# Gate-logit summation moved from an fp32 matmul to a split fp16 pair (part_hi / part_lo) for the first six batches

A Trainium2 kernel in raw Bass, reviewed for correctness before it was run.

## The reference

~~~python
import numpy as np
import jax
import jax.numpy as jnp
def _softmax(x, axis=-1):
    return jax.nn.softmax(x, axis=axis)
def _gelu(x):
    return jax.nn.gelu(x, approximate=True)
def _silu(x):
    return jax.nn.silu(x)
def _sigmoid(x):
    return jax.nn.sigmoid(x)
def _layernorm(x, axis=-1, eps=1e-05):
    m = jnp.mean(x, axis=axis, keepdims=True)
    v = jnp.var(x, axis=axis, keepdims=True)
    return (x - m) / jnp.sqrt(v + eps)
def _scatter_add(tgt, idx, src, axis=0):
    return tgt.at[idx].add(src)
def _segment_sum(src, seg, n):
    return jax.ops.segment_sum(src, seg, n)
kernel_name = 'mk_flamingo_gated_d1_seqx_r2_72094f'
def setup_inputs(seed: int=0):
    np.random.seed(seed)
    _w = jnp.asarray
    def _rec_inputs():
        import jax
        import jax.numpy as jnp
        _rk = jax.random.key(seed)
        x = -0.0002928 + 1 * jax.random.normal(jax.random.fold_in(_rk, 1), (8, 512, 512), jnp.float32)
        _lenS = 512 - jax.random.randint(jax.random.fold_in(_rk, 7), (8,), 0, max(1, 512 // 4) + 1, jnp.int32)
        _lenS2 = 120 - jax.random.randint(jax.random.fold_in(_rk, 8), (8,), 0, max(1, 120 // 4) + 1, jnp.int32)
        _ctx_1024P = jax.random.normal(jax.random.fold_in(_rk, 11), (8, 16, 512), jnp.float32)
        _ctx_1024c = jax.random.dirichlet(jax.random.fold_in(_rk, 511), 0.3 * jnp.ones((16,), jnp.float32), (8, 120))
        _ctx_1024t = jnp.einsum('bsk,bkd->bsd', _ctx_1024c, _ctx_1024P)
        _ctx_1024t = _ctx_1024t * jax.lax.rsqrt(jnp.mean(jnp.square(_ctx_1024t)) + 1e-12) * 0.953939
        ctx_1024 = -1.39393e-06 + 0.999914 * (_ctx_1024t + 0.3 * jax.random.normal(jax.random.fold_in(_rk, 611), (8, 120, 512), jnp.float32))
        _g = jax.random.normal(jax.random.fold_in(_rk, 9001), (2, 1), jnp.float32)
        _g = jnp.sign(_g) * jnp.maximum(jnp.abs(_g), 1.0) + (_g == 0) * 1.0
        g_xattn = _g[0]
        g_ffn = _g[1]
        return (x, ctx_1024, g_xattn, g_ffn)
    x, ctx_1024, g_xattn, g_ffn = _rec_inputs()
    def _L0_xattn_setup():
        import jax, jax.numpy as jnp
        import numpy as np
        D = 512
        H = 16
        E = 8
        DK = D // H
        B, S = (2, 1024)
        key = jax.random.key(seed)
        ks = jax.random.split(key, 16)
        sc = 1.0 / np.sqrt(D)
        inp = {'query': jax.random.normal(ks[0], (B, S, D), jnp.float32), 'key': jax.random.normal(ks[1], (B, S, D), jnp.float32), 'value': jax.random.normal(ks[2], (B, S, D), jnp.float32), 'Wq': jax.random.normal(ks[3], (D, D), jnp.float32) * sc, 'bq': jax.random.normal(ks[4], (D,), jnp.float32) * sc, 'Wk': jax.random.normal(ks[5], (D, D), jnp.float32) * sc, 'bk': jax.random.normal(ks[6], (D,), jnp.float32) * sc, 'Wv': jax.random.normal(ks[7], (D, D), jnp.float32) * sc, 'bv': jax.random.normal(ks[8], (D,), jnp.float32) * sc, 'We': jax.random.normal(ks[9], (E, D, D), jnp.float32) * sc, 'be': jax.random.normal(ks[10], (E, D), jnp.float32) * sc, 'Wo': jax.random.normal(ks[11], (D, D), jnp.float32) * sc, 'bo': jax.random.normal(ks[12], (D,), jnp.float32) * sc}
        return inp
    _L0_xattn_all = _L0_xattn_setup()
    _L0_xattn_in = {k: v for k, v in _L0_xattn_all.items() if k in ('Wq', 'bq', 'Wk', 'bk', 'Wv', 'bv', 'We', 'be', 'Wo', 'bo')}
    del _L0_xattn_all
    def _L0_ffn_setup():
        import jax, jax.numpy as jnp
        import numpy as np
        EXPERT_NUM = 8
        CAPACITY = 100
        key = jax.random.key(seed)
        k1, k2, k3 = jax.random.split(key, 3)
        B, S, H, E = (8, 1024, 512, EXPERT_NUM)
        x = jax.random.normal(k1, (B, S, H), dtype=jnp.float32)
        w_gate = jax.random.normal(k2, (H, E), dtype=jnp.float32) * 0.02
        w_expert = jax.random.normal(k3, (H, H), dtype=jnp.float32) * 0.02
        b_expert = jnp.zeros((H,), dtype=jnp.float32)
        return {'x': x, 'w_gate': w_gate, 'w_expert': w_expert, 'b_expert': b_expert}
    _L0_ffn_all = _L0_ffn_setup()
    _L0_ffn_in = {k: v for k, v in _L0_ffn_all.items() if k in ('w_gate', 'w_expert', 'b_expert')}
    del _L0_ffn_all
    return {'x': x, 'ctx_1024': ctx_1024, 'g_xattn': g_xattn, 'g_ffn': g_ffn, 'L0_xattn_Wq': _L0_xattn_in['Wq'], 'L0_xattn_bq': _L0_xattn_in['bq'], 'L0_xattn_Wk': _L0_xattn_in['Wk'], 'L0_xattn_bk': _L0_xattn_in['bk'], 'L0_xattn_Wv': _L0_xattn_in['Wv'], 'L0_xattn_bv': _L0_xattn_in['bv'], 'L0_xattn_We': _L0_xattn_in['We'], 'L0_xattn_be': _L0_xattn_in['be'], 'L0_xattn_Wo': _L0_xattn_in['Wo'], 'L0_xattn_bo': _L0_xattn_in['bo'], 'L0_ffn_w_gate': _L0_ffn_in['w_gate'], 'L0_ffn_w_expert': _L0_ffn_in['w_expert'], 'L0_ffn_b_expert': _L0_ffn_in['b_expert']}
def reference(x, ctx_1024, g_xattn, g_ffn, L0_xattn_Wq, L0_xattn_bq, L0_xattn_Wk, L0_xattn_bk, L0_xattn_Wv, L0_xattn_bv, L0_xattn_We, L0_xattn_be, L0_xattn_Wo, L0_xattn_bo, L0_ffn_w_gate, L0_ffn_w_expert, L0_ffn_b_expert):
    import jax
    import jax.numpy as jnp
    def _L0_xattn_ref(query, key, value, Wq, bq, Wk, bk, Wv, bv, We, be, Wo, bo):
        import jax, jax.numpy as jnp
        import numpy as np
        D = 512
        H = 16
        E = 8
        DK = D // H
        B, S = (2, 1024)
        b = query.shape[0]
        Q = (query @ Wq.T + bq).reshape(b, -1, H, DK).transpose(0, 2, 1, 3)
        K = (key @ Wk.T + bk).reshape(b, -1, H, DK).transpose(0, 2, 1, 3)
        V = (value @ Wv.T + bv).reshape(b, -1, H, DK).transpose(0, 2, 1, 3)
        scores = jnp.einsum('bhqd,bhkd->bhqk', Q, K) / jnp.sqrt(jnp.asarray(DK, Q.dtype))
        attn = jax.nn.softmax(scores, axis=-1)
        out = jnp.einsum('bhqk,bhkd->bhqd', attn, V)
        out = out.transpose(0, 2, 1, 3).reshape(b, -1, D)
        expert = jnp.einsum('bsd,eod->ebso', out, We) + be[:, None, None, :]
        expert = expert.mean(axis=0)
        return expert @ Wo.T + bo
    def _L0_ffn_ref(x, w_gate, w_expert, b_expert):
        import jax, jax.numpy as jnp
        import numpy as np
        EXPERT_NUM = 8
        CAPACITY = 100
        B, S, H = x.shape
        E, C = (EXPERT_NUM, CAPACITY)
        hs = x.reshape(-1, H)
        logits = hs @ w_gate
        probs = jax.nn.softmax(logits, axis=1)
        best = jnp.argmax(probs, axis=1)
        mask = jax.nn.one_hot(best, E, dtype=jnp.int32)
        gate = jnp.sum(probs * mask.astype(probs.dtype), axis=1)
        locations = jnp.cumsum(mask, axis=0) - 1
        mask = mask * (locations < C).astype(jnp.int32)
        loc_sum = jnp.sum(locations * mask, axis=1)
        new_gates = gate[:, None] * mask.astype(probs.dtype)
        loc_oh = jax.nn.one_hot(loc_sum, C, dtype=probs.dtype)
        combine = new_gates[:, :, None] * loc_oh[:, None, :]
        dispatch = (combine != 0).astype(hs.dtype)
        dispatched = jnp.einsum('tec,th->ech', dispatch, hs).reshape(E * C, H)
        expert_out = dispatched @ w_expert + b_expert
        combined = combine.reshape(-1, E * C) @ expert_out
        return combined.reshape(B, S, H)
    x = x + jnp.tanh(g_xattn[0]) * _L0_xattn_ref(_layernorm(x, axis=-1), ctx_1024, ctx_1024, L0_xattn_Wq, L0_xattn_bq, L0_xattn_Wk, L0_xattn_bk, L0_xattn_Wv, L0_xattn_bv, L0_xattn_We, L0_xattn_be, L0_xattn_Wo, L0_xattn_bo)
    x = x + jnp.tanh(g_ffn[0]) * _L0_ffn_ref(_layernorm(x, axis=-1), L0_ffn_w_gate, L0_ffn_w_expert, L0_ffn_b_expert)
    return x
_drawn_inputs = setup_inputs
def setup_inputs(seed=0):
    import zlib
    import numpy as np
    out = dict(_drawn_inputs(seed))
    spreads = {'L0_ffn_b_expert': (0.0, 0.8)}
    factors = {'L0_xattn_bq': 8.0,
     'L0_xattn_bk': 8.0,
     'L0_xattn_bv': 4.709,
     'L0_xattn_be': 4.279,
     'L0_ffn_w_gate': 3.606}
    for name, (base, spread) in spreads.items():
        noise = np.random.default_rng([zlib.crc32(name.encode()), seed]).standard_normal(out[name].shape)
        drawn = base * np.exp(spread * noise) if base else spread * noise
        out[name] = jnp.asarray(drawn.astype(out[name].dtype))
    for name, factor in factors.items():
        out[name] = (out[name] * factor).astype(out[name].dtype)
    return out
~~~

## The kernel before

This version passed the check below.

Parts that the change does not touch are left out, as marked.

~~~python
from contextlib import ExitStack
import concourse.bass as bass
from concourse import mybir
F32 = mybir.dt.float32
F32R = mybir.dt.float32r
F16 = mybir.dt.float16
BF16 = mybir.dt.bfloat16
U32 = mybir.dt.uint32
ALU = mybir.AluOpType
ACT = mybir.ActivationFunctionType
AX = mybir.AxisListType
P = 128
B, S, D = 8, 512, 512
SK = 120
H, DK = 16, 32
NE = 8
CAP = 100
NT = S // P
NK = D // P
HJ = P // DK
HALF = B // 2
SH = S // 2
QK_SCALE = 16.0
V_SCALE = 16.0
ATTN_SCALE = 4.0
RDEN_SCALE = 64.0
MIX_SCALE = 64.0
FFN_SCALE = 64.0
GATE_SCALE = 64.0
SUM_SCALE = 16.0
OUT_SCALE = 64.0
BIAS_SCALE = 16.0
SHIFT_UNIT = 1024.0
EPS = 1e-5
NX = 4
STACK = 3 * DK + 1
NW = 8
CT = (B * SK + P - 1) // P
WARM_FIRST, WARM_UNITS = 6, 7
TABLE_SCALE = 64.0
ACT_STACKS = ((2, 0), (2, 1))
STACK_DMAS = 3 * HJ - len(ACT_STACKS)
FAR = 1.0e6
def build(nc, x, ctx, g_xattn, g_ffn, Wq, bq, Wk, bk, Wv, bv, We, be, Wo, bo, w_gate, w_expert, b_expert, out):
    assert x.shape == (B, S, D) and ctx.shape == (B, SK, D) and H * DK == D
    ctx_flat = ctx.rearrange("b s d -> (b s) d")
    x_rows = x.rearrange("b (t p) d -> b p t d", p=P)
    out_rows = out.rearrange("b (t p) d -> b p t d", p=P)
    x_flat = x.rearrange("b s d -> (b s) d")
    out_flat = out.rearrange("b s d -> (b s) d")
    k_scratch = nc.dram_tensor("k_scratch", (B, 3 * DK, HJ, NK * SK), F16, kind="Internal").ap()
    with ExitStack() as st:
        def sb(name, shape, dt):
            return st.enter_context(nc.sbuf_tensor(name, shape, dt))
        def sem(name):
            return st.enter_context(nc.semaphore(name))
# ... lines 57 to 61 left out
        with nc.sbuf_tensor("wkT_hi", [P, NK, D], F16) as wkT_hi, nc.sbuf_tensor("wkT_lo", [P, NK, D], F16) as wkT_lo:
# ... lines 63 to 70 left out
        head_sel = sb("head_sel", [P, 2, NK, P], F16)
        gate_sum = sb("gate_sum", [P, 2 * NE], F32)
        low_row = sb("low_row", [P, 1], F32)
        hi_sign = sb("hi_sign", [P, 1], F32)
        wg = sb("wg", [P, NK, NE], F32)
        wg_over = sb("wg_over", [P, NE], F32)
        bv_bc = sb("bv_bc", [SK, D], F32)
        ctx_last = sb("ctx_last", [P, 2, NK, SK], F16)
        wgc = sb("wgc", [P, NK, DK], F32)
        wog = sb("wog", [P, NK, DK], F32)
        cb_col = sb("cb_col", [P, 1], F32)
        route_hi = sb("route_hi", [P, 2, NK, DK], F16)
        route_both = sb("route_both", [P, 2, NK, DK], F16)
        part_x = sb("part_x", [P, 2, S], F32)
        partT = sb("partT", [P, S], F32)
        pos_half = sb("pos_half", [P, NT], F32)
        std1 = sb("std1", [P, 3, NT], F32)
        bias_rows = sb("bias_rows", [3 * NK, P], F32)
        bias_cols = sb("bias_cols", [P, 3 * NK], F32)
        bias_unit = sb("bias_unit", [P, 3 * NK], F32)
        gates = sb("gates", [1, 2], F32)
        tanh_g = sb("tanh_g", [P, 2], F32)
        mix_scale = sb("mix_scale", [P, 1], F32)
        gate_scale = sb("gate_scale", [P, 1], F32)
        be_col = sb("be_col", [P, NK], F32)
        be_hi = sb("be_hi", [P, NK], F16)
        be_lo = sb("be_lo", [P, NK], F16)
        neg_half = sb("neg_half", [P, NT], F32)
        ones_col = sb("ones_col", [P, 1], F32)
        place_iota = sb("place_iota", [P, CAP], F32)
        tile_iota = sb("tile_iota", [P, NT], F32)
# ... lines 102 to 112 left out
        with ExitStack() as pro:
            def pb(name, shape, dt):
                return pro.enter_context(nc.sbuf_tensor(name, shape, dt))
# ... lines 116 to 178 left out
        ps = st.enter_context(nc.psum_tensor("ps", [P, 8, 512], F32))
# ... lines 180 to 240 left out
        s_rs2 = sem("s_rs2")
        s_x2n = sem("s_x2n")
        s_x2t = [[sem(f"s_x2t{part}{pair}") for part in ("h", "l")] for pair in range(2)]
        s_rowt = [[sem(f"s_rowt{part}{pair}") for part in ("h", "l")] for pair in range(2)]
        s_route = sem("s_route")
        s_sd1 = sem("s_sd1")
        s_mg = sem("s_mg")
        s_mgh = sem("s_mgh")
        s_mgl = sem("s_mgl")
        s_den = sem("s_den")
        s_gt = sem("s_gt")
        s_px = sem("s_px")
        s_pxe = sem("s_pxe")
        s_pat = sem("s_pat")
        s_pte = sem("s_pte")
        s_lg = sem("s_lg")
        s_lraw = sem("s_lraw")
        s_lsub = sem("s_lsub")
        s_lexp = sem("s_lexp")
        s_g = sem("s_g")
        s_ch = sem("s_ch")
        s_pl = sem("s_pl")
        s_plr = sem("s_plr")
        s_en = sem("s_en")
        s_tb = sem("s_tb")
        s_tab = sem("s_tab")
        s_row = sem("s_row")
        s_clr = sem("s_clr")
        s_warm = sem("s_warm")
        s_bex = sem("s_bex")
        s_rb = sem("s_rb")
# ... lines 272 to 274 left out
        s_welo = sem("s_welo")
        s_ga = [sem(f"s_ga{e}") for e in range(NE)]
        s_txn = sem("s_txn")
        s_tt = sem("s_tt")
        s_thi = sem("s_thi")
        s_tlo = sem("s_tlo")
        s_tmm = sem("s_tmm")
        s_to = sem("s_to")
        s_sca = sem("s_sca")
        s_x2h = sem("s_x2h")
        s_x2l = sem("s_x2l")
        s_lm = sem("s_lm")
        s_lc = sem("s_lc")
        s_lo = sem("s_lo")
        s_ls = sem("s_ls")
        SET, SETV, N_CONST = 15, 19, 3
        wg_rows = part_x[0:NK, :, :].rearrange("k a s -> k (a s)").rearrange("k (p e) -> k p e", e=NE)
        units, made, late = [], {}, []
        def unit(name, pe, needs=(), act=None, dve=None):
            n_act = sum(u["act"] is not None for u in units) + (act is not None)
            n_dve = sum(u["dve"] is not None for u in units) + (dve is not None)
            done = ([(s_pa, n_act)] if act else []) + ([(s_pv, n_dve)] if dve else [])
            i = len(units)
            if late:
                bank = (4, 7, 6, 4, 7, 6)[i - late[0]]
                before = next(u["done"] for u in reversed(units) if u["bank_no"] == bank)
            else:
                bank, before = i % 8, units[i - 8]["done"] if i >= 8 else []
            units.append(dict(pe=pe, needs=list(needs), free=before, bank=ps[:, bank, :], bank_no=bank,
                              act=act, dve=dve, done=done))
            made[name] = done
        def needs_of(*names):
            return [w for n in names for w in made[n]]
        def copy_evac(i, dst, view):
            if i % 2 == 0:
                return dict(act=lambda e, b: e.activation(dst, view(b), ACT.Copy))
            return dict(dve=lambda e, b: e.tensor_copy(dst, view(b)))
        def pair_evac(hi, lo, view, scale):
            return dict(act=lambda e, b: e.activation(hi, view(b), ACT.Copy, scale=scale),
                        dve=lambda e, b: e.scalar_tensor_tensor(out=lo, in0=view(b), scalar=scale,
# ... lines 315 to 332 left out
        def ctx_unit(t):
            n = ctx_tile(t).stop - t * P
            unit(("ctxT", t), turn(lambda i: ctx_raw[0:n, t, i * P:(i + 1) * P], NK, n, P),
                 consts + [(s_ctx[t], 16)],
                 **pair_evac(ctxT_hi[:, :, ctx_tile(t)], ctxT_lo[:, :, ctx_tile(t)],
                             lambda b: b[:, 0:NK * n].rearrange("p (k s) -> p k s", k=NK), 1.0))
        def weight_units(name, whole=None, pair=None, scale=1.0):
            for i in range(NK):
                pe = turn(lambda k, i=i: slots[slot_of[name]][:, i, k * P:(k + 1) * P], NK, P, P)
# ... lines 342 to 347 left out
                unit((name, i), pe, consts + [(s_wt[name][i], 16)], **evac)
        def products3(e, out_, a, b, low_waits=None):
            steps = [(k, pa, pb_) for k in range(NK) for pa, pb_ in ((0, 0), (0, 1), (1, 0))]
            if low_waits:
# ... lines 352 to 522 left out
        N_FIRST = len(units)
        FIRST_ACT = sum(u["act"] is not None for u in units)
        FIRST_DVE = sum(u["dve"] is not None for u in units)
        Q_BANK_DONE = next(u["done"] for u in reversed(units) if u["bank_no"] == 7)
# ... lines 527 to 530 left out
        N_LATE = len(units) - N_FIRST
        N_ACT = sum(u["act"] is not None for u in units)
        N_DVE = sum(u["dve"] is not None for u in units)
# ... lines 534 to 536 left out
        CTX_TURNED = 1 + max(i for i, u in enumerate(units) if u["done"] == made[("ctxT", CT - 1)])
# ... lines 538 to 679 left out
        def _(e):
            def mm(out_, a, b, start=True, stop=True, **kw):
                return e.matmul(out_, a, b, start=start, stop=stop, **kw)
            def prepare(_, i):
# ... lines 684 to 698 left out
            for i in range(N_FIRST):
                prepare(0, i)
                if i < WARM_UNITS:
                    warm(g1_b, 2)
            e.wait_ge(s_set, SET)
            def parts3(bank, a_hi, a_lo, b_hi, b_lo, hi_wait=None, lo_wait=None, steps_of=slice(None)):
                steps = [(a_hi(k), b(k), hi_wait, k) for k in range(NK) for b in (b_hi, b_lo)]
# ... lines 706 to 711 left out
            def scores(b, g):
                if g == 0:
                    e.wait_ge(s_setv, SETV - 2)
                    e.wait_ge(s_set, SET + 2)
                    e.wait_ge(s_rq, 16 * STACK_DMAS * (b + 1))
                    e.wait_ge(s_rsk, len(ACT_STACKS) * (b + 1))
# ... lines 718 to 769 left out
                e.wait_ge(s_xtl, 16 * b)
                if ok(b - 2):
                    e.wait_ge(s_x1, 4 * (b - 1))
                if b == 0:
                    e.wait_ge(s_route, 3)
                elif b == 1:
                    e.wait_ge(s_qhi, 4)
                    e.wait_ge(s_qlo, 4)
                route2(g0_b, 0, xnT_hi, xnT_lo).then_inc(s_px, 1)
            def route_attn(b, _):
                e.wait_ge(s_ahi, 4 * b + 4)
                e.wait_ge(s_alo, 4 * b + 4)
                e.wait_ge(s_at, 4 * b + 4)
                route2(num_b, 1, attn_hi, attn_lo).then_inc(s_pat, 1)
            def logits(b, _):
                e.wait_ge(s_pte, b + 1)
                for t in range(NT):
                    ins = mm(num_b[:, t * 2 * NE:(t + 1) * 2 * NE], partT[:, t * P:(t + 1) * P], gate_sum[:, :])
                ins.then_inc(s_lg, 1)
            def q_steps(b, g, steps_of):
                col = slice(g * P, (g + 1) * P)
                return parts3(pair_b[g % 2], lambda k: wqT_hi[:, k, col], lambda k: wqT_lo[:, k, col],
                              lambda k: xnT_hi[:, k, :], lambda k: xnT_lo[:, k, :], steps_of=steps_of)
            def q_begin(b, g):
                if g == 0:
                    if b == 0:
                        for s_, n in needs_of(*[("wqT", k) for k in range(NK)], *[("x", t) for t in range(NT)]) + Q_BANK_DONE:
                            e.wait_ge(s_, n)
                    e.wait_ge(s_xth, 16 * b)
                    e.wait_ge(s_xtl, 16 * b)
                    if ok(b - 2):
# ... lines 801 to 830 left out
            def spread_rden(b, g):
# ... lines 832 to 838 left out
                mm(bank[:, 0:SH], head_sel[:, 0, g, :], rden_both[:, :])
                mm(bank[:, SH:S], head_sel[:, 1, g, :], rden_both[:, :]).then_inc(s_bc, 1)
            def mix_steps(b, t, steps_of):
                tok = slice(t * P, (t + 1) * P)
# ... lines 843 to 869 left out
            def places(b, _):
# ... lines 871 to 882 left out
                mm(bank, ones_bf[:, :], base_cnt[:, b % 2, :, :].rearrange("p t e -> p (t e)"),
                   start=False).then_inc(s_pl, 1)
            def table_words(words):
                cols = slice(words.start * NE, words.stop * NE)
# ... lines 887 to 993 left out
        def _(e):
            def act(out_, in_, func=ACT.Copy, **kw):
                return e.activation(out_, in_, func, **kw)
            for i, b_ in enumerate((bq, bk, bo)):
# ... lines 998 to 1016 left out
            def first_rows():
                e.wait_ge(*made["gates"][0])
                act(mix_scale[:, :], tanh_g[:, 0:1], scale=MIX_SCALE / (NE * SUM_SCALE * OUT_SCALE)).then_inc(s_tanh, 1)
                act(gate_scale[:, :], tanh_g[:, 0:1], scale=MIX_SCALE / NE).then_inc(s_tanh, 1)
                e.wait_ge(s_tanh, 2)
                e.wait_ge(s_pt, CTX_TURNED)
# ... lines 1023 to 1034 left out
            def sum_high(_, __):
                e.wait_ge(s_ws, NE - 1)
                act(sum_hi[:, :, :], w_sum[:, :, :], scale=SUM_SCALE).then_inc(s_sumh, 1)
            def rden_high(b, _):
                e.wait_ge(s_rec, b + 1)
                e.wait_ge(s_bc, 4 * b)
                act(rden_hi[:, :], rden[:, :], scale=hi_sign[:, 0:1]).then_inc(s_rhi, 1)
            def shift_row(b, _):
                e.wait_ge(s_mt, b + 1)
                e.wait_ge(s_rsh, 16 * b)
                act(shift[:, :], den_b[0:H, :], scale=1.0 / SHIFT_UNIT).then_inc(s_sh, 1)
                if b == B - 1:
                    e.wait_ge(s_sh, B)
# ... lines 1048 to 1050 left out
            def attn_high(b, g):
# ... lines 1052 to 1054 left out
                act(attn_hi[:, g, :], attn[:, g, :]).then_inc(s_ahi, 1)
            def exp(b, g):
                if b == 0 and g == 0:
                    e.wait_ge(s_ws, NE - 1)
                e.wait_ge(s_sc, 4 * b + g + 1)
                e.wait_ge(s_val, max(0, 4 * b + g - 1))
                act(probs[:, g % 2, :, :], quad[0:SK, :, :], ACT.Exp,
                    scale=1.0 / (QK_SCALE * QK_SCALE * float(DK) ** 0.5)).then_inc(s_ex, 1)
            def q_high(b, g):
                e.wait_ge(s_q, 4 * b + g + 1)
                e.wait_ge(s_rq, 16 * STACK_DMAS * b)
                e.wait_ge(s_ms, 4 * b)
                act(q_hi[:, g, :], pair_b[g % 2], ACT.Identity, bias=bias_cols[:, g:g + 1]).then_inc(s_qhi, 1)
            def stack_q(b, i):
                part, j = ACT_STACKS[i]
                e.wait_ge(s_qhi, 4 * b + 4)
                e.wait_ge(s_sc, 4 * b)
                act(q_stack[part * DK:(part + 1) * DK, j, :, :],
                    q_hi[j * DK:(j + 1) * DK, :, :]).then_inc(s_rsk, 1)
            def value_out(b, g):
                e.wait_ge(s_val, 4 * b + g + 1)
                e.wait_ge(s_ahi, 4 * b)
                e.wait_ge(s_alo, 4 * b)
                act(attn[:, g, :], value_bank(b, g), scale=1.0 / RDEN_SCALE).then_inc(s_num, 1)
            def route_x_out(b, _):
                e.wait_ge(s_px, b + 1)
                e.wait_ge(s_pte, max(0, b - 1))
                act(part_x[:, b % 2, :], g0_b).then_inc(s_pxe, 1)
            def gate_exp(b, _):
                e.wait_ge(s_lsub, b + 1)
                act(l_exp[:, :, :], l_sub[:, :, :], ACT.Exp).then_inc(s_lexp, 1)
            def expert_high(b, _):
                if b == B - 1:
                    e.wait_ge(s_we, 16)
                    e.wait_ge(s_q, 4 * B)
                    act(wqT_hi[:, :, :], xb[:, B % NX, :, :], scale=FFN_SCALE).then_inc(s_wehi, 1)
            def gate_mix_high(b, _):
                if b == 0:
                    e.wait_ge(s_mg, 1)
                    for part in (route_hi, route_both):
                        act(part[:, 1, :, NE:2 * NE],
                            g0_b[:, 0:NK * NE].rearrange("p (k e) -> p k e", k=NK),
                            scale=ATTN_SCALE * MIX_SCALE).then_inc(s_mgh, 1)
            def row_norm(_, x_):
                e.wait_ge(s_ga[x_], 16)
# ... lines 1100 to 1118 left out
                e.wait_ge(s_sc, 4 * B)
                act(x2_parts[0][:, t, :], xn[:, t, :]).then_inc(s_x2h, 1)
            late_unit = lambda i: (prepare, 1, N_FIRST + i)
            run([-1], [
                (q_high, 1, 0), (route_x_out, 1, 0), (q_high, 1, 1), (sum_high, 1, 0), (q_high, 1, 2), (q_high, 1, 3),
                (stack_q, 1, 0),
                (stack_q, 1, 1), late_unit(1), (x_hi, 2, 0), (x_hi, 2, 1), (shift_row, 1, 0), late_unit(2),
                (x_hi, 2, 2), (x_hi, 2, 3), late_unit(3), (exp, 1, 0), late_unit(4), late_unit(5),
            ])
            run(range(0, B - 2), [
                (exp, 0, 1), (value_out, 0, 0), (exp, 0, 2), (x_hi, 2, 0), (value_out, 0, 1), (x_hi, 2, 1),
                (route_x_out, 1, 0), (x_hi, 2, 2), (exp, 0, 3), (gate_mix_high, 0, 0), (q_high, 1, 0), (x_hi, 2, 3),
                (value_out, 0, 2), (value_out, 0, 3), (gate_exp, -1, 0),
                (rden_high, 0, 0), (q_high, 1, 1), (attn_high, 0, 0), (q_high, 1, 2), (attn_high, 0, 1),
                (attn_high, 0, 2), (attn_high, 0, 3), (q_high, 1, 3),
                (stack_q, 1, 0), (stack_q, 1, 1), (shift_row, 1, 0), (exp, 1, 0),
            ])
            run([B - 2], [
                (exp, 0, 1), (value_out, 0, 0), (exp, 0, 2), (value_out, 0, 1),
                (route_x_out, 1, 0), (gate_exp, -1, 0), (exp, 0, 3), (q_high, 1, 0),
                (value_out, 0, 2), (value_out, 0, 3),
                (rden_high, 0, 0), (q_high, 1, 1), (attn_high, 0, 0), (q_high, 1, 2), (attn_high, 0, 1),
                (attn_high, 0, 2), (attn_high, 0, 3), (q_high, 1, 3),
                (stack_q, 1, 0), (stack_q, 1, 1), (expert_high, 1, 0), (shift_row, 1, 0), (exp, 1, 0),
            ])
            run([B - 1], [
                (exp, 0, 1), (value_out, 0, 0), (gate_exp, -1, 0), (exp, 0, 2), (value_out, 0, 1),
                (exp, 0, 3), (row_norm, 0, 0), (value_out, 0, 2), (row_high, 0, 0), (value_out, 0, 3),
                (row_norm, 0, 1), (rden_high, 0, 0), (row_high, 0, 1), (row_norm, 0, 2), (attn_high, 0, 0),
                (attn_high, 0, 1), (row_norm, 0, 3), (row_high, 0, 2), (attn_high, 0, 2), (attn_high, 0, 3),
                (row_high, 0, 3), (row_norm, 0, 4), (row_high, 0, 4),
# ... lines 1150 to 1153 left out
        def _(e):
            e.memset(wgc[:, :, :], 0.0).then_inc(s_setv, 1)
            e.memset(den_sel[:, :], 0.0).then_inc(s_setv, 1)
            e.wait_ge(s_setv, 2)
            for h in range(2):
                first = h * (NK * DK + DK // 2)
                e.memset(den_sel[:, first:first + NK * (DK + 1)].rearrange("p (g c) -> p g c", g=NK)[:, :, 0:DK // 2:NK],
                         1.0 / (ATTN_SCALE * RDEN_SCALE)).then_inc(s_setv, 1)
            e.wait_ge(s_set, 3)
            for h in range(2):
                row_of = ident[:, :].rearrange("p (j h c g) -> p h c g j", h=2, c=NK, g=NK)
                e.tensor_tensor(head_sel[:, h, :, :].rearrange("p g (j d) -> p g j d", d=DK),
                                row_of[:, h, 0, :, :].unsqueeze(3).to_broadcast([P, NK, HJ, DK]),
                                row_of[:, h, 1, :, :].unsqueeze(3).to_broadcast([P, NK, HJ, DK]),
                                ALU.add).then_inc(s_setv, 1)
            e.tensor_reduce(low_row[:, :], ident[:, :].rearrange("p (m o g) -> p o m g", o=2, g=NK)[:, 1, :, :],
                            AX.XY, ALU.add).then_inc(s_setv, 1)
            e.wait_ge(s_setv, 7)
            e.tensor_scalar(hi_sign[:, :], low_row[:, :], 2.0, -1.0, ALU.mult, ALU.add).then_inc(s_setv, 1)
            e.tensor_reduce(gate_sum[:, :], ident[:, :].rearrange("p (k h c) -> p c k h", k=NK, h=2),
                            AX.XY, ALU.add).then_inc(s_setv, 1)
            e.wait_ge(s_setv, 9)
            for half, unit_of in enumerate((1.0 / GATE_SCALE, 1.0 / (ATTN_SCALE * MIX_SCALE))):
                cols = slice(half * NE, (half + 1) * NE)
                e.tensor_scalar(gate_sum[:, cols], gate_sum[:, cols], unit_of, None, ALU.mult).then_inc(s_setv, 1)
            for part in (route_hi, route_both):
                e.memset(part[:, :, :, :], 0.0).then_inc(s_setv, 1)
            e.memset(cb_col[:, :], 0.0).then_inc(s_setv, 1)
            e.memset(wog[:, :, :], 0.0).then_inc(s_setv, 1)
            e.memset(bias_unit[:, 0:2 * NK], QK_SCALE).then_inc(s_setv, 1)
            e.memset(bias_unit[:, 2 * NK:3 * NK], 1.0).then_inc(s_setv, 1)
            e.wait_ge(s_setv, SETV - 2)
            def stats1(b, t):
                e.wait_ge(s_x[b % NX], 16 * (b // NX + 1))
                if b:
                    e.wait_ge(s_mv1, 4 * b)
                e.bn_stats(bn_raw[:, 0, t, :], xb[:, b % NX, t, :]).then_inc(s_bn1, 1)
            def moments1(b, _):
                for t in range(NT):
                    e.wait_ge(s_bn1, 4 * b + t + 1)
                    e.bn_aggr(mv[:, b % 2, t, :], bn_raw[:, 0, t, :]).then_inc(s_mv1, 1)
            def prepare(_, i):
                u = units[i]
                if u["dve"] is not None:
                    e.wait_ge(s_pt, i + 1)
                    if u["act"] is not None:
                        e.wait_ge(*u["done"][0])
                    u["dve"](e, u["bank"]).then_inc(s_pv, 1)
            def normalise1(b, t):
# ... lines 1203 to 1206 left out
                e.tensor_scalar(xn[:, t, :], xb[:, b % NX, t, :], mv[:, b % 2, t, 0:1], rstd[:, b % 2, t:t + 1],
                                ALU.subtract, ALU.mult).then_inc(s_xn, 1)
            def x_lo(b, t):
                e.wait_ge(s_xhi, 4 * (b - 1) + t + 1)
                e.wait_ge(s_xtl, 16 * (b - 1))
                e.tensor_tensor(xn_lo[:, :, t, :], xn[:, t, :].rearrange("p (k s) -> p k s", k=NK),
                                xn_hi[:, :, t, :], ALU.subtract).then_inc(s_xlo, 1)
            for i in range(N_FIRST):
                prepare(0, i)
                if units[i]["done"] == made["wg_mean"]:
# ... lines 1217 to 1221 left out
                    e.scalar_tensor_tensor(out=route_both[:, 0, :, 2 * NE:3 * NE], in0=wgc[:, :, NE:2 * NE], scalar=GATE_SCALE,
                                           in1=route_hi[:, 0, :, 0:NE], op0=ALU.mult,
                                           op1=ALU.subtract).then_inc(s_route, 1)
                if units[i]["done"] == made[("k", 1, 1)]:
                    for t in range(NT):
# ... lines 1227 to 1233 left out
            def sum_low(_, k):
                e.wait_ge(s_sumh, 1)
                cols = slice(k * P, (k + 1) * P)
                e.scalar_tensor_tensor(out=sum_lo[:, :, cols], in0=w_sum[:, :, cols], scalar=SUM_SCALE,
                                       in1=sum_hi[:, :, cols], op0=ALU.mult, op1=ALU.subtract).then_inc(s_suml, 1)
            def scale_bias(_, __):
                e.wait_ge(*made["gates"][0])
                e.wait_ge(*made["mix_bias"][0])
                e.wait_ge(*made["cb"][0])
                e.tensor_scalar(mix_bias[:, :], mix_bias[:, :], tanh_g[:, 0:1], None, ALU.mult).then_inc(s_setv, 1)
                e.tensor_scalar(cb_col[0:2 * NE, :], cb_col[0:2 * NE, :], tanh_g[0:2 * NE, 0:1], ATTN_SCALE * MIX_SCALE,
                                ALU.mult, ALU.mult).then_inc(s_setv, 1)
            def reciprocal(b, _):
                e.wait_ge(s_den, b + 1)
# ... lines 1248 to 1250 left out
            def rden_low(b, _):
                e.wait_ge(s_rhi, b + 1)
                e.wait_ge(s_rec, b + 1)
                e.scalar_tensor_tensor(out=rden_both[:, :], in0=rden[:, :], scalar=low_row[:, 0:1],
                                       in1=rden_hi[:, :], op0=ALU.mult, op1=ALU.subtract).then_inc(s_rlo, 1)
            def divide(b, g):
                e.wait_ge(s_bc, 4 * b + g + 1)
                e.tensor_tensor(attn[:, g, :], (den_b, num_b)[g % 2], attn[:, g, :], ALU.mult).then_inc(s_at, 1)
            def x1_tile(b, t):
                e.wait_ge(s_mix, 4 * b + t + 1)
# ... lines 1261 to 1277 left out
            def normalise2(b, t):
# ... lines 1279 to 1281 left out
                e.tensor_scalar(xn[:, t, :], xb[:, b % NX, t, :], known[:, b % 2, t, 2:3],
                                known[:, b % 2, t, 1:2], ALU.subtract, ALU.mult).then_inc(s_x2n, 1)
            def q_low(b, g):
                e.wait_ge(s_qhi, 4 * b + g + 1)
                e.scalar_tensor_tensor(out=q_lo[:, g, :], in0=pair_b[g % 2], scalar=bias_cols[:, g:g + 1],
                                       in1=q_hi[:, g, :], op0=ALU.add, op1=ALU.subtract).then_inc(s_qlo, 1)
            def maxima(b, g):
                e.wait_ge(s_ms, 4 * b + g + 1)
                e.wait_ge(s_mt, b)
                e.tensor_reduce(neg_max[:, :, :, g], quad[:, :, 0:NT * SK].rearrange("p j (t s) -> p t j s", t=NT),
                                AX.X, ALU.max, negate=True).then_inc(s_mx, 1)
            steps = [0]
            def link(ins):
                steps[0] += 1
                ins.then_inc(s_g, 1)
                e.wait_ge(s_g, steps[0])
            def wide(a):
                return a.unsqueeze(2).to_broadcast([P, NT, NE])
            def route_sum(b, _):
                e.wait_ge(s_setv, SETV)
                e.wait_ge(s_pat, b + 1)
                e.wait_ge(s_pxe, b + 1)
                e.wait_ge(s_lg, b)
                e.scalar_tensor_tensor(out=partT[:, :], in0=num_b, scalar=cb_col[:, 0:1], in1=part_x[:, b % 2, :],
                                       op0=ALU.add, op1=ALU.add).then_inc(s_pte, 1)
            def logit_sum(b, _):
                e.wait_ge(s_lg, b + 1)
                e.wait_ge(s_sd1, b + 1)
                lg = num_b[:, 0:NT * 2 * NE].rearrange("p (t h e) -> p t h e", h=2, e=NE)
                link(e.tensor_tensor(l_raw[:, :, :], lg[:, :, 0, :], wide(std1[:, b % 3, :]), ALU.mult))
                e.tensor_tensor(l_raw[:, :, :], l_raw[:, :, :], lg[:, :, 1, :], ALU.add).then_inc(s_lraw, 1)
            def logit_gap(b, _):
                e.wait_ge(s_lraw, b + 1)
                link(e.tensor_reduce(l_max[:, :], l_raw[:, :, :], AX.X, ALU.max))
                link(e.tensor_tensor(l_dif[:, :, :], l_raw[:, :, :], wide(l_max[:, :]), ALU.subtract))
            def logit_scale(b, _):
                e.wait_ge(s_rs2, b + 1 if b < B - 1 else B + 1)
                e.tensor_tensor(l_sub[:, :, :], l_dif[:, :, :], wide(known[:, b % 2, :, 1]), ALU.mult).then_inc(s_lsub, 1)
            def choose(b, _):
                flat = "p t e -> p (t e)"
                link(e.scalar_tensor_tensor(out=ranked[:, :, :].rearrange(flat), in0=l_dif[:, :, :].rearrange(flat),
# ... lines 1323 to 1326 left out
                for t in range(NT):
# ... lines 1328 to 1331 left out
                    else:
                        ins.then_inc(s_ch, 1)
            def gate_value(b, _):
                e.wait_ge(s_lexp, b + 1)
                e.wait_ge(s_en, b)
                link(e.tensor_reduce(l_sum[:, :], l_exp[:, :, :], AX.X, ALU.add))
                e.reciprocal(known[:, b % 2, :, 0], l_sum[:, :]).then_inc(s_gt, 1)
            def gate_mix_low(b, _):
                if b == 0:
                    e.wait_ge(s_mgh, 2)
                    e.scalar_tensor_tensor(out=route_both[:, 1, :, 3 * NE:4 * NE],
                                           in0=g0_b[:, 0:NK * NE].rearrange("p (k e) -> p k e", k=NK),
                                           scalar=ATTN_SCALE * MIX_SCALE, in1=route_hi[:, 1, :, NE:2 * NE],
                                           op0=ALU.mult, op1=ALU.subtract).then_inc(s_mgl, 1)
            def expert_low(b, half):
                if b < B - 1:
# ... lines 1348 to 1350 left out
                e.scalar_tensor_tensor(out=wqT_lo[:, k, :], in0=xb[:, B % NX, k, :], scalar=FFN_SCALE,
                                       in1=wqT_hi[:, k, :], op0=ALU.mult, op1=ALU.subtract).then_inc(s_welo, 1)
            def read_places(b, _):
                e.wait_ge(s_pl, b + 1)
# ... lines 1355 to 1365 left out
            def value_words(b):
                link(e.tensor_scalar(word[:, :, 2:5], known[:, b % 2, :, 0:3], TABLE_SCALE, None, ALU.mult))
                link(e.scalar_tensor_tensor(out=word[:, :, 5:8], in0=known[:, b % 2, :, 0:3], scalar=TABLE_SCALE,
                                            in1=word[:, :, 2:5], op0=ALU.mult, op1=ALU.subtract))
            def enter_rows(b, _):
                e.wait_ge(s_set, SET)
                e.wait_ge(s_gt, b + 1)
                e.wait_ge(s_tb, b)
# ... lines 1374 to 1380 left out
            def enter_values(b, _):
# ... lines 1382 to 1384 left out
                write_entries(slice(2, NW)).then_inc(s_en, 1)
            def enter_places(b, _):
                e.wait_ge(s_tb, b)
                for t in range(NT):
# ... lines 1389 to 1410 left out
                (sum_low, 1, 3), (normalise1, 2, 0), (normalise1, 2, 1), (normalise1, 2, 2), (normalise1, 2, 3),
                late_unit(1), (x_lo, 2, 0), (x_lo, 2, 1), late_unit(2), (x_lo, 2, 2), (x_lo, 2, 3), late_unit(3),
                (scale_bias, 1, 0), late_unit(4),
            ])
            run(range(0, B - 2), [
                (logit_sum, -1, 0), (stats1, 2, 0), (stats1, 2, 1), (stats1, 2, 2), (stats1, 2, 3), (moments1, 2, 0),
                (add_table, -2, 0), (stats2, -1, 2), (stats2, -1, 3), (moments2, -1, 0),
                (normalise1, 2, 0), (normalise1, 2, 1), (normalise1, 2, 2), (normalise1, 2, 3),
                (logit_gap, -1, 0), (logit_scale, -1, 0), (choose, -1, 0), (x_lo, 2, 0), (x_lo, 2, 1), (gate_mix_low, 0, 0), (read_places, -1, 0),
                (x_lo, 2, 2), (q_low, 1, 0), (x_lo, 2, 3),
                (reciprocal, 0, 0), (maxima, 1, 0), (rden_low, 0, 0), (q_low, 1, 1),
                (divide, 0, 0), (divide, 0, 1), (divide, 0, 2), (divide, 0, 3), (q_low, 1, 2), (maxima, 1, 1),
                (q_low, 1, 3),
                (maxima, 1, 2), (x1_tile, 0, 0), (maxima, 1, 3), (x1_tile, 0, 1),
                (route_sum, 0, 0), (stats2, 0, 0), (stats2, 0, 1), (x1_tile, 0, 2),
                (gate_value, -1, 0), (enter_rows, -1, 0), (enter_places, -1, 0),
                (x1_tile, 0, 3),
            ])
            run([B - 2], [
                (logit_sum, -1, 0), (add_table, -2, 0), (stats2, -1, 2), (stats2, -1, 3), (moments2, -1, 0),
                (logit_gap, -1, 0), (choose, -1, 0), (logit_scale, -1, 0), (read_places, -1, 0), (gate_value, -1, 0),
                (enter_rows, -1, 0), (enter_places, -1, 0), (q_low, 1, 0),
                (reciprocal, 0, 0), (maxima, 1, 0), (rden_low, 0, 0), (q_low, 1, 1),
                (divide, 0, 0), (divide, 0, 1), (divide, 0, 2), (divide, 0, 3), (q_low, 1, 2), (maxima, 1, 1),
                (q_low, 1, 3),
                (maxima, 1, 2), (x1_tile, 0, 0), (maxima, 1, 3), (route_sum, 0, 0), (x1_tile, 0, 1),
                (stats2, 0, 0), (logit_sum, 0, 0), (logit_gap, 0, 0), (choose, 0, 0), (stats2, 0, 1), (x1_tile, 0, 2),
                (stats2, 0, 2), (expert_low, 1, 0), (add_table, -1, 0), (x1_tile, 0, 3), (read_places, 0, 0), (enter_token, 0, 0), (enter_places, 0, 0), (stats2, 0, 3),
                (moments2, 0, 0),
            ])
            def row_index(b, _):
# ... lines 1442 to 1457 left out
            def row_lo(_, x_):
                e.wait_ge(s_thi, x_ + 1)
                if x_ >= 4:
                    e.wait_ge(s_xtl, 16 * (B - 1))
                    e.tensor_tensor(row_parts[1][0:CAP, x_ - 4, :], row_n[:, x_ % 4, :], row_parts[0][0:CAP, x_ - 4, :],
                                    ALU.subtract).then_inc(s_tlo, 1)
                    return
                tok = slice(x_ * P, x_ * P + CAP)
                bank = tail_bank("row", x_).rearrange("p (k s) -> p k s", k=NK)[:, :, 0:CAP]
                e.tensor_tensor(xnT_lo[:, :, tok], bank, xnT_hi[:, :, tok],
                                ALU.subtract).then_inc(s_tlo, 1)
            def row_bias(_, x_):
                e.wait_ge(s_bex, 16)
# ... lines 1471 to 1479 left out
            def last_attn_low(b, g):
# ... lines 1481 to 1483 left out
                e.tensor_tensor(attn_lo[:, g, :], attn[:, g, :], attn_hi[:, g, :],
                                ALU.subtract).then_inc(s_alo, 1)
            def x2_lo(_, t):
                e.wait_ge(s_x2h, t + 1)
                e.tensor_tensor(x2_parts[1][:, t, :], xn[:, t, :], x2_parts[0][:, t, :], ALU.subtract).then_inc(s_x2l, 1)
            def last_coefs(b, _):
                e.wait_ge(s_gt, b + 1)
# ... lines 1491 to 1530 left out
        def _(e):
# ... lines 1532 to 1612 left out
            def attn_low(b, g):
# ... lines 1614 to 1616 left out
                e.tensor_tensor(attn_lo[:, g, :], attn[:, g, :], attn_hi[:, g, :],
                                ALU.subtract).then_inc(s_alo, 1)
            def add_bias(b, _):
                e.wait_ge(s_setv, SETV)
                e.wait_ge(s_xn, 4 * b + 4)
                for t in range(NT):
# ... lines 1623 to 1637 left out
            e.indirect_dma_start(
                out=rows[:, 0, :], out_offset=None, in_=x_flat[:, :],
                in_offset=bass.IndirectOffsetOnAxis(ap=row_ix[:, 0:1], axis=0),
                bounds_check=B * S - 1, oob_is_err=False).then_inc(s_warm, 16)
            run([B - 1], [(rstd2, -1, 0)])
            e.wait_ge(s_warm, 16)
            e.wait_ge(s_st, 16 * (B - 2 + NT))
            e.wait_ge(s_row, 1)
            def gather(x_):
                e.indirect_dma_start(
                    out=rows[:, x_, :], out_offset=None, in_=out_flat[0:(B - 1) * S, :],
                    in_offset=bass.IndirectOffsetOnAxis(ap=row_ix[:, x_:x_ + 1], axis=0),
                    bounds_check=(B - 1) * S - 1, oob_is_err=False).then_inc(s_ga[x_], 16)
            for x_ in range(NE):
                gather(x_)
# ... lines 1653 to 1662 left out
_INS = ['x', 'ctx_1024', 'g_xattn', 'g_ffn', 'L0_xattn_Wq', 'L0_xattn_bq', 'L0_xattn_Wk', 'L0_xattn_bk',
        'L0_xattn_Wv', 'L0_xattn_bv', 'L0_xattn_We', 'L0_xattn_be', 'L0_xattn_Wo', 'L0_xattn_bo',
        'L0_ffn_w_gate', 'L0_ffn_w_expert', 'L0_ffn_b_expert']
def kernel(**inputs):
# ... lines 1667 to 1672 left out
    for name in _INS:
        a = _np.ascontiguousarray(inputs[name])
        arrays[f"in_{name}_dram"] = a
        args.append(nc.dram_tensor(f"in_{name}_dram", a.shape, _mybir.dt.from_np(a.dtype), kind="ExternalInput").ap())
    out = nc.dram_tensor("out_0_dram", (B, S, D), F32, kind="ExternalOutput").ap()
# ... lines 1678 to 1681 left out
~~~

## The change

The routing logits come from a matmul of `partT` against the selection matrix `gate_sum`, both fp32. For batches 0 to 5 the change splits `partT`, scaled by 1/16, into an fp16 high part made on ScalarE and an fp16 remainder made on VectorE. It multiplies both by a 16x copy, `gate_sum16`, in one PSUM accumulation group. The aim is to replace fp32 PE passes with cheaper fp16 ones at nearly the same precision; the last two batches keep the fp32 path.

~~~diff
--- before.py
+++ after.py
@@ -29,8 +29,9 @@
 GATE_SCALE = 64.0
 SUM_SCALE = 16.0
 OUT_SCALE = 64.0
 BIAS_SCALE = 16.0
+PART_SCALE = 1.0 / 16.0
 SHIFT_UNIT = 1024.0
 EPS = 1e-5
 NX = 4
 STACK = 3 * DK + 1
@@ -82,8 +83,11 @@
         route_hi = sb("route_hi", [P, 2, NK, DK], F16)
         route_both = sb("route_both", [P, 2, NK, DK], F16)
         part_x = sb("part_x", [P, 2, S], F32)
         partT = sb("partT", [P, S], F32)
+        part_hi = sb("part_hi", [P, S], F16)
+        part_lo = sb("part_lo", [P, S], F16)
+        gate_sum16 = sb("gate_sum16", [P, 2 * NE], F16)
         pos_half = sb("pos_half", [P, NT], F32)
         std1 = sb("std1", [P, 3, NT], F32)
         bias_rows = sb("bias_rows", [3 * NK, P], F32)
         bias_cols = sb("bias_cols", [P, 3 * NK], F32)
@@ -252,8 +256,10 @@
         s_px = sem("s_px")
         s_pxe = sem("s_pxe")
         s_pat = sem("s_pat")
         s_pte = sem("s_pte")
+        s_pth = sem("s_pth")
+        s_ptl = sem("s_ptl")
         s_lg = sem("s_lg")
         s_lraw = sem("s_lraw")
         s_lsub = sem("s_lsub")
         s_lexp = sem("s_lexp")
@@ -286,9 +292,9 @@
         s_lm = sem("s_lm")
         s_lc = sem("s_lc")
         s_lo = sem("s_lo")
         s_ls = sem("s_ls")
-        SET, SETV, N_CONST = 15, 19, 3
+        SET, SETV, N_CONST = 15, 20, 3
         wg_rows = part_x[0:NK, :, :].rearrange("k a s -> k (a s)").rearrange("k (p e) -> k p e", e=NE)
         units, made, late = [], {}, []
         def unit(name, pe, needs=(), act=None, dve=None):
             n_act = sum(u["act"] is not None for u in units) + (act is not None)
@@ -781,8 +787,17 @@
                 e.wait_ge(s_alo, 4 * b + 4)
                 e.wait_ge(s_at, 4 * b + 4)
                 route2(num_b, 1, attn_hi, attn_lo).then_inc(s_pat, 1)
             def logits(b, _):
+                if b < B - 2:
+                    e.wait_ge(s_pth, b + 1)
+                    e.wait_ge(s_ptl, b + 1)
+                    for t in range(NT):
+                        out_ = num_b[:, t * 2 * NE:(t + 1) * 2 * NE]
+                        mm(out_, part_hi[:, t * P:(t + 1) * P], gate_sum16[:, :], stop=False)
+                        ins = mm(out_, part_lo[:, t * P:(t + 1) * P], gate_sum16[:, :], start=False)
+                    ins.then_inc(s_lg, 1)
+                    return
                 e.wait_ge(s_pte, b + 1)
                 for t in range(NT):
                     ins = mm(num_b[:, t * 2 * NE:(t + 1) * 2 * NE], partT[:, t * P:(t + 1) * P], gate_sum[:, :])
                 ins.then_inc(s_lg, 1)
@@ -1079,8 +1094,12 @@
             def route_x_out(b, _):
                 e.wait_ge(s_px, b + 1)
                 e.wait_ge(s_pte, max(0, b - 1))
                 act(part_x[:, b % 2, :], g0_b).then_inc(s_pxe, 1)
+            def part_high(b, _):
+                e.wait_ge(s_pte, b + 1)
+                e.wait_ge(s_lg, b)
+                act(part_hi[:, :], partT[:, :], scale=PART_SCALE).then_inc(s_pth, 1)
             def gate_exp(b, _):
                 e.wait_ge(s_lsub, b + 1)
                 act(l_exp[:, :, :], l_sub[:, :, :], ACT.Exp).then_inc(s_lexp, 1)
             def expert_high(b, _):
@@ -1130,9 +1149,9 @@
                 (route_x_out, 1, 0), (x_hi, 2, 2), (exp, 0, 3), (gate_mix_high, 0, 0), (q_high, 1, 0), (x_hi, 2, 3),
                 (value_out, 0, 2), (value_out, 0, 3), (gate_exp, -1, 0),
                 (rden_high, 0, 0), (q_high, 1, 1), (attn_high, 0, 0), (q_high, 1, 2), (attn_high, 0, 1),
                 (attn_high, 0, 2), (attn_high, 0, 3), (q_high, 1, 3),
-                (stack_q, 1, 0), (stack_q, 1, 1), (shift_row, 1, 0), (exp, 1, 0),
+                (stack_q, 1, 0), (stack_q, 1, 1), (shift_row, 1, 0), (part_high, 0, 0), (exp, 1, 0),
             ])
             run([B - 2], [
                 (exp, 0, 1), (value_out, 0, 0), (exp, 0, 2), (value_out, 0, 1),
                 (route_x_out, 1, 0), (gate_exp, -1, 0), (exp, 0, 3), (q_high, 1, 0),
@@ -1181,8 +1200,9 @@
             e.memset(cb_col[:, :], 0.0).then_inc(s_setv, 1)
             e.memset(wog[:, :, :], 0.0).then_inc(s_setv, 1)
             e.memset(bias_unit[:, 0:2 * NK], QK_SCALE).then_inc(s_setv, 1)
             e.memset(bias_unit[:, 2 * NK:3 * NK], 1.0).then_inc(s_setv, 1)
+            e.tensor_scalar(gate_sum16[:, :], gate_sum[:, :], 1.0 / PART_SCALE, None, ALU.mult).then_inc(s_setv, 1)
             e.wait_ge(s_setv, SETV - 2)
             def stats1(b, t):
                 e.wait_ge(s_x[b % NX], 16 * (b // NX + 1))
                 if b:
@@ -1303,8 +1323,12 @@
                 e.wait_ge(s_pxe, b + 1)
                 e.wait_ge(s_lg, b)
                 e.scalar_tensor_tensor(out=partT[:, :], in0=num_b, scalar=cb_col[:, 0:1], in1=part_x[:, b % 2, :],
                                        op0=ALU.add, op1=ALU.add).then_inc(s_pte, 1)
+            def part_low(b, _):
+                e.wait_ge(s_pth, b + 1)
+                e.scalar_tensor_tensor(out=part_lo[:, :], in0=partT[:, :], scalar=PART_SCALE, in1=part_hi[:, :],
+                                       op0=ALU.mult, op1=ALU.subtract).then_inc(s_ptl, 1)
             def logit_sum(b, _):
                 e.wait_ge(s_lg, b + 1)
                 e.wait_ge(s_sd1, b + 1)
                 lg = num_b[:, 0:NT * 2 * NE].rearrange("p (t h e) -> p t h e", h=2, e=NE)
@@ -1422,9 +1446,9 @@
                 (divide, 0, 0), (divide, 0, 1), (divide, 0, 2), (divide, 0, 3), (q_low, 1, 2), (maxima, 1, 1),
                 (q_low, 1, 3),
                 (maxima, 1, 2), (x1_tile, 0, 0), (maxima, 1, 3), (x1_tile, 0, 1),
                 (route_sum, 0, 0), (stats2, 0, 0), (stats2, 0, 1), (x1_tile, 0, 2),
-                (gate_value, -1, 0), (enter_rows, -1, 0), (enter_places, -1, 0),
+                (part_low, 0, 0), (gate_value, -1, 0), (enter_rows, -1, 0), (enter_places, -1, 0),
                 (x1_tile, 0, 3),
             ])
             run([B - 2], [
                 (logit_sum, -1, 0), (add_table, -2, 0), (stats2, -1, 2), (stats2, -1, 3), (moments2, -1, 0),
~~~

## The check

The check is the build for the chip, then a run in the instruction-level simulator with its race detector on. The run must end, and the outputs must be finite and agree with the reference within bounds. The ways it can end:

A. it passes
B. a data race: two accesses to the same memory (SBUF, PSUM or DRAM) that nothing orders, a PSUM bank conflict among them
C. a semaphore race: a wait that different increments can meet, or an increment or clear that is not ordered with a wait and can change what the wait sees
D. deadlock or hang: instructions wait on each other for ever, whether the build finds the cycle, the simulator stops, or the run times out
E. NaN or inf turns up in an output or on the way
F. wrong values: finite, but they differ from the reference by more than the check allows
G. a read of memory that was never written or still holds another tile's data, or an access out of bounds
H. the build refuses the kernel: no space, an operand or instruction that the hardware rules do not allow, or a check of the builder such as low-precision accumulation
I. the chip stops the program with an error

## The review, before the run

**Setup counter.** VectorE increments `s_setv` as follows:
- wgc and den_sel: 2; the den_sel halves: 4; head_sel: 6; low_row: 7; hi_sign: 8.
- gate_sum reduce: 9; its two in-place scalings: 10 and 11.
- The route memsets: 13; cb_col: 14; wog: 15; bias_unit: 17; the new `gate_sum16`: 18.
- `scale_bias` adds two, giving 20.

`SETV = 20` and `SETV - 2 = 18` therefore fit. Waits written against SETV only become stricter, and the new increment comes after the old positions 1 to 17.

**gate_sum to gate_sum16 (least trusted).** The new `e.tensor_scalar(gate_sum16[:, :], gate_sum[:, :], 1.0 / PART_SCALE, ...)` reads all 16 columns of `gate_sum`. Those columns are written by the two scalings that make counts 10 and 11. The last wait on this queue before the read is `e.wait_ge(s_setv, 9)`, which covers only the reduce. The next one, `e.wait_ge(s_setv, SETV - 2)`, comes after the read. Six memsets lie between but carry no wait.

This is a same-engine read-after-write with no semaphore. The Trainium skill's VectorE page says the drain does not make such a pair safe and that a semaphore is the ordering. It also reports that one intervening op hid the effect on silicon, so the values would probably be right. A detector that builds order from semaphores would still see an unordered pair.

The rest of the kernel treats program order as insufficient, even at long distance:
- `stats1` waits on VectorE's own `s_mv1`.
- `moments1` waits on `s_bn1` for each tile.
- `value_out` waits on ScalarE's own `s_ahi`.
- `route_sum` waits for `SETV` because VectorE itself writes `cb_col`.
- `link` waits after each op.

A wait for 11 is missing here.

**partT.** `route_sum(b)` writes it after `s_lg >= b`. `logits(b-1)` waited for `s_pth` and `s_ptl` at b, so both new readers have finished. `part_low` reads partT behind `s_pth`, which ScalarE raises after `s_pte`; this closes the VectorE self-dependency.

**part_hi / part_lo, single-buffered.** `part_high(b)` waits `s_lg >= b`, so the PE reads and `part_low(b-1)` are done. `part_low(b)` inherits that order through `s_pth`. Safe.

**num_b bank.** `logits(b)` overwrites what `route_sum(b)` read. The order runs s_pte, then s_pth and s_ptl, then PE. Safe.

**PSUM flags.** Each tile's high product starts the group and its low product uses `start=False`. The next tile starts only after that pair. Clearing the bank's bits leaves finished columns intact.

**Trips.** `part_high` and `part_low` run for b = 0..5, which matches `b < B - 2`. Batches 6 and 7 read fp32 partT, and `route_sum(6)` waits for `logits(5)`.

**Deadlock.** `part_high(b)` sits behind `shift_row(b+1)`, and `part_low(b)` sits behind `x1_tile(b, 2)`. PE must issue the max transposes of b+1 and mix tile 2 of b before `logits(b)`. The PE schedule is not shown. `logit_sum` opens the following trip, which suggests late logits, so some risk remains.

**Numerics.** gate_sum16 holds 1/4 and 1/16, exact in fp16, and the factors 1/16 and 16 cancel. The split keeps about 22 bits. Overflow needs partT near one million.

**Build.** The cost is 2080 bytes per partition and two semaphores, with unknown slack. The dtype mixes already occur in `sum_low` and elsewhere.

Chances: A 17%, B 66%, C 2%, D 7%, E 1%, F 3%, G 1%, H 3%, I 0%.

Forecast: B

## The result

The version failed with a data race.

~~~text
RaceCondition: Single-core race (core 0)
READ(gate_sum) without proper synchronization with prior op WRITE(gate_sum) which is DVE instruction #10, but this READ is only synchronized with DVE instructions through #9.
Prior Instruction I-5480 : DVE TensorScalarPtr wait:S[s_setv]>=9 out=[dt.float32@gate_sum_set:[[16, 128], [1, 8]]] in=[dt.float32@gate_sum_set:[[16, 128], [1, 8]], 0.015625] op0=AluOpType.mult reverse0=False op1=AluOpType.bypass reverse1=False apply_transpose=False is_tensor_scalar_addr=False is_scalar_tensor_tensor=False is_tensor_tensor_scan=False negate_second_output=False  update:S[s_setv]++1
Current Instruction I-5488 : DVE TensorScalarPtr out=[dt.float16@gate_sum16_set:[[16, 128], [1, 16]]] in=[dt.float32@gate_sum_set:[[16, 128], [1, 16]], 16] op0=AluOpType.mult reverse0=False op1=AluOpType.bypass reverse1=False apply_transpose=False is_tensor_scalar_addr=False is_scalar_tensor_tensor=False is_tensor_tensor_scan=False negate_second_output=False  update:S[s_setv]++1
~~~

## The repair

A later version passed the same check. Against the failing version:

~~~diff
--- before.py
+++ after.py
@@ -1195,18 +1195,19 @@
             for half, unit_of in enumerate((1.0 / GATE_SCALE, 1.0 / (ATTN_SCALE * MIX_SCALE))):
                 cols = slice(half * NE, (half + 1) * NE)
                 e.tensor_scalar(gate_sum[:, cols], gate_sum[:, cols], unit_of, None, ALU.mult).then_inc(s_setv, 1)
             for part in (route_hi, route_both):
                 e.memset(part[:, :, :, :], 0.0).then_inc(s_setv, 1)
             e.memset(cb_col[:, :], 0.0).then_inc(s_setv, 1)
             e.memset(wog[:, :, :], 0.0).then_inc(s_setv, 1)
             e.memset(bias_unit[:, 0:2 * NK], QK_SCALE).then_inc(s_setv, 1)
             e.memset(bias_unit[:, 2 * NK:3 * NK], 1.0).then_inc(s_setv, 1)
+            e.wait_ge(s_setv, 11)
             e.tensor_scalar(gate_sum16[:, :], gate_sum[:, :], 1.0 / PART_SCALE, None, ALU.mult).then_inc(s_setv, 1)
             e.wait_ge(s_setv, SETV - 2)
             def stats1(b, t):
                 e.wait_ge(s_x[b % NX], 16 * (b // NX + 1))
                 if b:
                     e.wait_ge(s_mv1, 4 * b)
                 e.bn_stats(bn_raw[:, 0, t, :], xb[:, b % NX, t, :]).then_inc(s_bn1, 1)
             def moments1(b, _):
                 for t in range(NT):
~~~

## Why

**The fault.** The change adds a VectorE read of `gate_sum` in the setup stretch:

`e.tensor_scalar(gate_sum16[:, :], gate_sum[:, :], 1.0 / PART_SCALE, None, ALU.mult).then_inc(s_setv, 1)`

Nothing orders it after the last writes of `gate_sum`.

**The count.** VectorE's first eleven setup instructions each raise `s_setv` by one:
- 1 and 2: the memsets of `wgc` and `den_sel`.
- 3 and 4: the two `den_sel` stripes.
- 5 and 6: the two `head_sel` adds.
- 7 and 8: `low_row` and `hi_sign`.
- 9: the `gate_sum` reduce.
- 10 and 11: the two in-place scalings of `gate_sum`, one per half of eight columns.

`e.wait_ge(s_setv, 9)` stands before number 10, so it orders the scalings after the reduce. Six memsets follow (two route tensors, `cb_col`, `wog`, two parts of `bias_unit`). They raise the count to 17 without any wait. Then comes the new read, number 18. The next wait, `e.wait_ge(s_setv, SETV - 2)`, stands after it.

So when number 18 is issued, VectorE has proof of completion only through number 9. That is the message: the earlier write is "DVE instruction #10" and the read "is only synchronized with DVE instructions through #9". The printed prior instruction waits on `S[s_setv]>=9`, covers eight columns and multiplies by 0.015625. That is `1.0 / GATE_SCALE` with 64, the first scaling. The read covers all sixteen columns, so it also overlaps the eight that number 11 writes. Number 11 is just as unordered, but the message names only number 10.

**Why the earlier version passed.** In the printed code no VectorE instruction read `gate_sum` after the scalings. Its reader there was the matmul in `logits`. That matmul waits on `s_pte`, which `route_sum` raises after its own `e.wait_ge(s_setv, SETV)`. The new read bypasses that chain.

**The repair.** One line is added, immediately before the read: `e.wait_ge(s_setv, 11)`. Eleven is the count reached when both scalings have finished, so it covers every column read. It is a real completion wait that the engine executes, so it cures the missing order and does not merely hide it from the detector. Waiting for 10 would leave the second half open. The remaining lines of that diff are context and did not change.

The raised `SETV = 20`, the waits on `s_pth` and `s_ptl`, the fp16 pair in `logits` and the places of `part_high` and `part_low` in the schedules all stay as they were. The later version passes with them, so none of them was at fault, and the check's bounds accept the split arithmetic.

**Not settled.** No run shows what values `gate_sum16` would have held without the wait. The cost of the wait was not measured either.

## On a chip

Probably no harm in practice, though nothing in the program guarantees it. The Trainium skill's "VectorE: DVE Perf Modes" page reports stale reads between two consecutive VectorE instructions without a semaphore, and says one VectorE instruction in between removed the effect in the cases measured; here six memsets lie between number 11 and the read. No chip run of this kernel is shown.

## The review in hindsight

The forecast was right in letter, buffer and line. The deciding step was to number the `s_setv` increments and set them against the waits on the same queue. The scalings came out as 10 and 11, the last wait before the read as 9, and `SETV - 2` as lying after the read. The review also saw that the six memsets carry no wait and so give no order, however far apart they put the two accesses. It named the missing wait for 11, which is the line the repair added.

The step from the skill's measurement to the check was sound too. It separated what the silicon would probably do from what a detector that follows semaphores would report.

The 7% kept for a deadlock rested on the PE schedule, which is left out above. The repaired version ran to its end with the same schedule, which closes that doubt. No real flaw stands out.

## What to carry to other kernels

When a change adds a setup instruction that reads a constant built earlier on the same engine, find the last write of every column it reads and look for a wait on that write's count before the read. Program order and intervening instructions without waits did not count as order for the race detector in this read after write, even on one in-order queue. Raising a total such as `SETV` lets the waits written against it still cover the instructions they covered before, but it does nothing for a new reader that stands ahead of the wait on that total.
